# First raw-Bass version of the four-layer conditioned residual stack, with per-engine software pipelining over 128 samples

A Trainium2 kernel in raw Bass, reviewed for correctness before it was run.

## The reference

~~~python
import numpy as np
import jax
import jax.numpy as jnp
def _softmax(x, axis=-1):
    return jax.nn.softmax(x, axis=axis)
def _gelu(x):
    return jax.nn.gelu(x, approximate=True)
def _silu(x):
    return jax.nn.silu(x)
def _sigmoid(x):
    return jax.nn.sigmoid(x)
def _layernorm(x, axis=-1, eps=1e-05):
    m = jnp.mean(x, axis=axis, keepdims=True)
    v = jnp.var(x, axis=axis, keepdims=True)
    return (x - m) / jnp.sqrt(v + eps)
def _scatter_add(tgt, idx, src, axis=0):
    return tgt.at[idx].add(src)
def _segment_sum(src, seg, n):
    return jax.ops.segment_sum(src, seg, n)
kernel_name = 'mk_cond_resid_d4_seqx_r2_0e01d8'
def setup_inputs(seed: int=0):
    np.random.seed(seed)
    _w = jnp.asarray
    def _rec_inputs():
        import jax
        import jax.numpy as jnp
        _rk = jax.random.key(seed)
        x = -0.0003929 + 0.9999 * jax.random.normal(jax.random.fold_in(_rk, 1), (128, 128, 512), jnp.float32)
        _lenS = 128 - jax.random.randint(jax.random.fold_in(_rk, 7), (128,), 0, max(1, 128 // 4) + 1, jnp.int32)
        _lenS2 = 128 - jax.random.randint(jax.random.fold_in(_rk, 8), (128,), 0, max(1, 128 // 4) + 1, jnp.int32)
        itok_B_0_7 = jax.random.randint(jax.random.fold_in(_rk, 11), (128,), 0, 8, jnp.int32)
        condB_deltat = jax.random.uniform(jax.random.fold_in(_rk, 12), (128,), jnp.float32, 0.0, 1.99976)
        itok_B_0_63 = jax.random.randint(jax.random.fold_in(_rk, 13), (128,), 0, 64, jnp.int32)
        itok_B_0_8 = jax.random.randint(jax.random.fold_in(_rk, 14), (128,), 0, 9, jnp.int32)
        return (x, itok_B_0_7, condB_deltat, itok_B_0_63, itok_B_0_8)
    x, itok_B_0_7, condB_deltat, itok_B_0_63, itok_B_0_8 = _rec_inputs()
    def _L0_cond_setup():
        import jax, jax.numpy as jnp
        import numpy as np
        S, O, H = (8, 512, 512)
        B, N = (32, 256)
        key = jax.random.key(seed)
        k1, k2, k3, k4 = jax.random.split(key, 4)
        x = jax.random.normal(k1, (B, N, H), dtype=jnp.float32)
        subject_id = jax.random.randint(k2, (B,), 0, S)
        wbound = jnp.sqrt(2.0 / 6.0) * jnp.sqrt(3.0 / H)
        weight = jax.random.uniform(k3, (S, O, H), minval=-wbound, maxval=wbound, dtype=jnp.float32)
        bbound = 1.0 / jnp.sqrt(H)
        bias = jax.random.uniform(k4, (S, O), minval=-bbound, maxval=bbound, dtype=jnp.float32)
        return {'x': x, 'subject_id': subject_id, 'weight': weight, 'bias': bias}
    _L0_cond_all = _L0_cond_setup()
    _L0_cond_in = {k: v for k, v in _L0_cond_all.items() if k in ('weight', 'bias')}
    del _L0_cond_all
    def _L1_cond_setup():
        import jax, jax.numpy as jnp
        import numpy as np
        B, F, T = (128, 64, 512)
        key = jax.random.key(seed)
        k1, k2, k3, k4 = jax.random.split(key, 4)
        x = jax.random.normal(k1, (B, 2 * F, T), dtype=jnp.float32)
        delta_t = jax.random.uniform(k2, (B,), dtype=jnp.float32, minval=0.5, maxval=2.0)
        amplitudes = jax.random.uniform(k3, (F,), dtype=jnp.float32, minval=0.7, maxval=1.3)
        frequencies = jax.random.uniform(k4, (F,), dtype=jnp.float32, minval=0.0, maxval=2.0 * np.pi)
        return {'x': x, 'delta_t': delta_t, 'amplitudes': amplitudes, 'frequencies': frequencies}
    _L1_cond_all = _L1_cond_setup()
    _L1_cond_in = {k: v for k, v in _L1_cond_all.items() if k in ('amplitudes', 'frequencies')}
    del _L1_cond_all
    def _L2_cond_setup():
        import jax, jax.numpy as jnp
        import numpy as np
        NUM_CATEGORIES = 64
        INPUT_DIM = 512
        HIDDEN_DIM = 512
        B = 128
        S = 64
        key = jax.random.key(seed)
        kx, kc, kw = jax.random.split(key, 3)
        x = jax.random.normal(kx, (B, S, INPUT_DIM), dtype=jnp.float32)
        cat_ids = jax.random.randint(kc, (B,), 0, NUM_CATEGORIES, dtype=jnp.int32)
        W = 0.02 * jax.random.normal(kw, (NUM_CATEGORIES, INPUT_DIM, HIDDEN_DIM), dtype=jnp.float32)
        b = jnp.zeros((NUM_CATEGORIES, HIDDEN_DIM), dtype=jnp.float32)
        return {'x': x, 'cat_ids': cat_ids, 'W': W, 'b': b}
    _L2_cond_all = _L2_cond_setup()
    _L2_cond_in = {k: v for k, v in _L2_cond_all.items() if k in ('W', 'b')}
    del _L2_cond_all
    def _L3_cond_setup():
        import jax, jax.numpy as jnp
        import numpy as np
        LN_EPS = 1e-05
        key = jax.random.key(seed)
        ks = jax.random.split(key, 8)
        B, S, H, A, L = (32, 1024, 512, 128, 10)
        return {'hidden_states': jax.random.normal(ks[0], (B, S, H), dtype=jnp.float32), 'language_ids': jax.random.randint(ks[1], (B,), 0, L, dtype=jnp.int64), 'W1': jax.random.normal(ks[2], (L, H, A), dtype=jnp.float32) * (1.0 / np.sqrt(H)), 'b1': jnp.zeros((L, A), dtype=jnp.float32), 'W2': jax.random.normal(ks[3], (L, A, H), dtype=jnp.float32) * (1.0 / np.sqrt(A)), 'b2': jnp.zeros((L, H), dtype=jnp.float32), 'gamma': jnp.ones((L, H), dtype=jnp.float32), 'beta': jnp.zeros((L, H), dtype=jnp.float32)}
    _L3_cond_all = _L3_cond_setup()
    _L3_cond_in = {k: v for k, v in _L3_cond_all.items() if k in ('W1', 'b1', 'W2', 'b2', 'gamma', 'beta')}
    del _L3_cond_all
    return {'x': x, 'itok_B_0_7': itok_B_0_7, 'condB_deltat': condB_deltat, 'itok_B_0_63': itok_B_0_63, 'itok_B_0_8': itok_B_0_8, 'L0_cond_weight': _L0_cond_in['weight'], 'L0_cond_bias': _L0_cond_in['bias'], 'L1_cond_amplitudes': _L1_cond_in['amplitudes'], 'L1_cond_frequencies': _L1_cond_in['frequencies'], 'L2_cond_W': _L2_cond_in['W'], 'L2_cond_b': _L2_cond_in['b'], 'L3_cond_W1': _L3_cond_in['W1'], 'L3_cond_b1': _L3_cond_in['b1'], 'L3_cond_W2': _L3_cond_in['W2'], 'L3_cond_b2': _L3_cond_in['b2'], 'L3_cond_gamma': _L3_cond_in['gamma'], 'L3_cond_beta': _L3_cond_in['beta']}
def reference(x, itok_B_0_7, condB_deltat, itok_B_0_63, itok_B_0_8, L0_cond_weight, L0_cond_bias, L1_cond_amplitudes, L1_cond_frequencies, L2_cond_W, L2_cond_b, L3_cond_W1, L3_cond_b1, L3_cond_W2, L3_cond_b2, L3_cond_gamma, L3_cond_beta):
    import jax
    import jax.numpy as jnp
    def _L0_cond_ref(x, subject_id, weight, bias):
        import jax, jax.numpy as jnp
        import numpy as np
        S, O, H = (8, 512, 512)
        B, N = (32, 256)
        W = weight[subject_id]
        b = bias[subject_id]
        y = jnp.einsum('bnh,boh->bno', x, W) + b[:, None, :]
        return y
    def _L1_cond_ref(x, delta_t, amplitudes, frequencies):
        import jax, jax.numpy as jnp
        import numpy as np
        B, F, T = (128, 64, 512)
        Bn = x.shape[0]
        Fn = amplitudes.shape[0]
        a = amplitudes[None, :] ** delta_t[:, None]
        ang = frequencies[None, :] * delta_t[:, None]
        c = a * jnp.cos(ang)
        s = a * jnp.sin(ang)
        xr = x.reshape(Bn, Fn, 2, -1)
        x0, x1 = (xr[:, :, 0], xr[:, :, 1])
        out0 = c[..., None] * x0 - s[..., None] * x1
        out1 = s[..., None] * x0 + c[..., None] * x1
        return jnp.stack([out0, out1], axis=2).reshape(x.shape)
    def _L2_cond_ref(x, cat_ids, W, b):
        import jax, jax.numpy as jnp
        import numpy as np
        NUM_CATEGORIES = 64
        INPUT_DIM = 512
        HIDDEN_DIM = 512
        B = 128
        S = 64
        selected_W = W[cat_ids]
        selected_b = b[cat_ids]
        out = jnp.einsum('bsd,bdh->bsh', x, selected_W) + selected_b[:, None, :]
        return out
    def _L3_cond_ref(hidden_states, language_ids, W1, b1, W2, b2, gamma, beta):
        import jax, jax.numpy as jnp
        import numpy as np
        LN_EPS = 1e-05
        w1 = W1[language_ids]
        w2 = W2[language_ids]
        h = jnp.einsum('bsh,bha->bsa', hidden_states, w1) + b1[language_ids][:, None, :]
        h = jax.nn.relu(h)
        adapted = jnp.einsum('bsa,bah->bsh', h, w2) + b2[language_ids][:, None, :]
        x = hidden_states + adapted
        mean = jnp.mean(x, axis=-1, keepdims=True)
        var = jnp.mean(jnp.square(x - mean), axis=-1, keepdims=True)
        normed = (x - mean) * jax.lax.rsqrt(var + LN_EPS)
        return normed * gamma[language_ids][:, None, :] + beta[language_ids][:, None, :]
    x = x + _L0_cond_ref(x, itok_B_0_7, L0_cond_weight, L0_cond_bias)
    x = x + _L1_cond_ref(x, condB_deltat, L1_cond_amplitudes, L1_cond_frequencies)
    x = x + _L2_cond_ref(x, itok_B_0_63, L2_cond_W, L2_cond_b)
    x = x + _L3_cond_ref(x, itok_B_0_8, L3_cond_W1, L3_cond_b1, L3_cond_W2, L3_cond_b2, L3_cond_gamma, L3_cond_beta)
    return x
_drawn_inputs = setup_inputs
def setup_inputs(seed=0):
    import zlib
    import numpy as np
    out = dict(_drawn_inputs(seed))
    spreads = {'L2_cond_b': (0.0, 0.1),
     'L3_cond_b1': (0.0, 0.331),
     'L3_cond_b2': (0.0, 0.1),
     'L3_cond_gamma': (1.0, 0.2),
     'L3_cond_beta': (0.0, 0.1)}
    factors = {}
    for name, (base, spread) in spreads.items():
        noise = np.random.default_rng([zlib.crc32(name.encode()), seed]).standard_normal(out[name].shape)
        drawn = base * np.exp(spread * noise) if base else spread * noise
        out[name] = jnp.asarray(drawn.astype(out[name].dtype))
    for name, factor in factors.items():
        out[name] = (out[name] * factor).astype(out[name].dtype)
    return out
~~~

## The kernel

A first version; none has passed the check yet.

The kernel runs all four conditioned layers for each sample on-chip, overlapping neighbouring samples across the five engines with hand-written semaphores. Layer weights other than the category matrix stay resident in SBUF. The residuals of layers 0 and 2 are folded into the weights by adding an identity, and layer 1 becomes one token-mixing matmul that also transposes the activations. Four samples are peeled at each end, and a loop unrolled by four handles the rest, so buffer slots are static and semaphore targets follow from the sample index.

~~~python
import concourse.bass as bass
from concourse import mybir
from contextlib import ExitStack
fp32 = mybir.dt.float32
i32 = mybir.dt.int32
ALU = mybir.AluOpType
ACT = mybir.ActivationFunctionType
LN_EPS = 1e-5
PI = 3.14159265358979
PI_BELOW = 3.1415925
TWO_PI = (6.28125, 1.9350051879882812e-3, 3.0199159819388e-7)
ROUND = 12582912.0
def conditioned_residual_stack(
    nc: bass.Bass,
    xT: bass.AP,
    subject: bass.AP,
    category: bass.AP,
    language: bass.AP,
    delta_t: bass.AP,
    W0T: bass.AP,
    b0: bass.AP,
    amp_tok: bass.AP,
    freq_tok: bass.AP,
    W2: bass.AP,
    b2: bass.AP,
    W1: bass.AP,
    b1T: bass.AP,
    Wup: bass.AP,
    bup: bass.AP,
    gamma: bass.AP,
    beta: bass.AP,
    out: bass.AP,
):
    B, P, C, N = xT.shape
    S, D = b0.shape
    K = b2.shape[0]
    L, A = b1T.shape[1], b1T.shape[0]
    U = 4
    YB = 4
    LAST = B - 1
    ctx = ExitStack()
    with ctx:
        def sb(name, shape, dt=fp32):
            return ctx.enter_context(nc.sbuf_tensor(name, shape, dt))
        def pb(name, shape):
            return ctx.enter_context(nc.psum_tensor(name, shape, fp32))
        def sem(name):
            return ctx.enter_context(nc.semaphore(name))
        w0_sb = sb("w0_sb", [P, S * C * D])
        w1_sb = sb("w1_sb", [P, L * C * A])
        wup_sb = sb("wup_sb", [A, L * D])
        b0_sb = sb("b0_sb", [P, S * D])
        gamma_sb = sb("gamma_sb", [P, L * D])
        beta_sb = sb("beta_sb", [P, L * D])
        b1_sb = sb("b1_sb", [A, L])
        ids = sb("ids", [1, 3 * B], i32)
        ident = sb("ident", [P, P])
        signed_swap = sb("signed_swap", [N, N])
        cos1 = sb("cos1", [N, B])
        sin1 = sb("sin1", [N, B])
        x_in = [sb(f"x_in{i}", [P, C * N]) for i in range(2)]
        w2_in = [sb(f"w2_in{i}", [P, C * D]) for i in range(2)]
        b2_in = [sb(f"b2_in{i}", [P, D]) for i in range(2)]
        x1 = sb("x1", [N, D])
        diag = sb("diag", [N, N])
        mix = [sb(f"mix{i}", [N, N]) for i in range(2)]
        x2T = sb("x2T", [P, C * N])
        x3 = [sb(f"x3_{i}", [N, D]) for i in range(2)]
        x3beta = [sb(f"x3beta{i}", [N, D]) for i in range(2)]
        x3T = sb("x3T", [P, C * N])
        h = sb("h", [N, A])
        hT = [sb(f"hT{i}", [A, N]) for i in range(2)]
        yb = [sb(f"yb{i}", [N, D]) for i in range(YB)]
        stats = sb("stats", [N, 6])
        mean_var = sb("mean_var", [N, 2])
        var_eps = sb("var_eps", [N, 1])
        eps = sb("eps", [N, 1])
        minus_half = sb("minus_half", [N, 1])
        rstd = sb("rstd", [N, 1])
        dt_sb = x1[:, 0:B]
        ang = x1[:, B:2 * B]
        turns = x1[:, 2 * B:3 * B]
        angle_sin = x1[:, 3 * B:4 * B]
        angle_cos = x3[0][:, 0:B]
        power = x3[0][:, B:2 * B]
        sine = x3[0][:, 2 * B:3 * B]
        cosine = x3[0][:, 3 * B:4 * B]
        cols = stats[:, 0:2]
        ps_l0 = pb("ps_l0", [N, D])
        ps_mix = pb("ps_mix", [P, C * N])
        ps_l2 = pb("ps_l2", [N, D])
        ps_x3T = pb("ps_x3T", [P, C * N])
        ps_h = pb("ps_h", [N, A])
        ps_hT = pb("ps_hT", [A, N])
        ps_up = pb("ps_up", [N, D])
        ids_loaded = sem("ids_loaded")
        small_loaded = sem("small_loaded")
        w0_loaded = sem("w0_loaded")
        b0_loaded = sem("b0_loaded")
        l3_loaded = sem("l3_loaded")
        x_loaded = [sem(f"x_loaded{i}") for i in range(2)]
        w2_loaded = [sem(f"w2_loaded{i}") for i in range(2)]
        b2_loaded = [sem(f"b2_loaded{i}") for i in range(2)]
        yb_loaded = [sem(f"yb_loaded{i}") for i in range(YB)]
        out_stored = [sem(f"out_stored{i}") for i in range(YB)]
        zeroed = sem("zeroed")
        consts_made = sem("consts_made")
        w0_folded = sem("w0_folded")
        power_made = sem("power_made")
        chained = sem("chained")
        angles_reduced = sem("angles_reduced")
        trig_made = sem("trig_made")
        coef_made = sem("coef_made")
        l0_done = sem("l0_done")
        mix_done = sem("mix_done")
        l2_done = sem("l2_done")
        x3T_done = sem("x3T_done")
        h_done = sem("h_done")
        hT_done = sem("hT_done")
        up_done = sem("up_done")
        x1_made = sem("x1_made")
        diag_made = sem("diag_made")
        mix_made = sem("mix_made")
        x2T_made = sem("x2T_made")
        w2_folded = sem("w2_folded")
        x3_made = sem("x3_made")
        x3T_made = sem("x3T_made")
        h_made = sem("h_made")
        hT_made = sem("hT_made")
        x3bias_made = sem("x3bias_made")
        x3beta_made = sem("x3beta_made")
        y_made = sem("y_made")
        stats_made = sem("stats_made")
        mean_made = sem("mean_made")
        var_eps_made = sem("var_eps_made")
        rstd_made = sem("rstd_made")
        scaled_made = sem("scaled_made")
        out_made = sem("out_made")
        block = ctx.enter_context(nc.Block())
        def subject_of(eng, s):
            return eng.value_load(ids[0:1, bass.ds(s, 1)], min_val=0, max_val=S - 1)
        def category_of(eng, s):
            return eng.value_load(ids[0:1, bass.ds(B + s, 1)], min_val=0, max_val=K - 1)
        def language_of(eng, s):
            return eng.value_load(ids[0:1, bass.ds(2 * B + s, 1)], min_val=0, max_val=L - 1)
        def diagonal_of(tile):
            return bass.AP(tile[:, :].tensor, 0, [[C * D, P], [D + P, C], [1, P]])
        def over_samples(eng, step):
            for s in range(U):
                step(s, s, s)
            with nc.Fori(U, B - U, U, engines=[eng.engine]) as i:
                for j in range(U):
                    step(i + j, U, j)
            for j in range(U):
                step(B - U + j, B - U + j, j)
        @block.sync
        def _(sp):
            for n, row in enumerate((subject, category, language)):
                sp.dma_start(ids[0:1, n * B:(n + 1) * B], row).then_inc(ids_loaded, 16)
            sp.dma_start(dt_sb, delta_t.partition_broadcast(N)).then_inc(small_loaded, 16)
            sp.dma_start(cols[:, 0:1], amp_tok).then_inc(small_loaded, 16)
            sp.dma_start(cols[:, 1:2], freq_tok).then_inc(small_loaded, 16)
            sp.dma_start(x_in[0][:, :], xT[0].rearrange("p c n -> p (c n)")).then_inc(x_loaded[0], 16)
            sp.dma_start(b0_sb[:, :], b0.rearrange("s d -> (s d)").partition_broadcast(P)).then_inc(b0_loaded, 16)
            sp.dma_start(w0_sb[:, :], W0T.rearrange("p s c d -> p (s c d)")).then_inc(w0_loaded, 16)
            sp.wait_ge(ids_loaded, 48)
            def step(s, k, j):
                cat = category_of(sp, s)
                if k >= 2:
                    sp.wait_ge(l2_done, s - 1)
                sp.dma_start(w2_in[j % 2][:, :], W2[bass.ds(cat, 1)].rearrange("o p c d -> p (o c d)"))\
                    .then_inc(w2_loaded[j % 2], 16)
                if k >= 2:
                    sp.wait_ge(x3_made, s - 1)
                sp.dma_start(b2_in[j % 2][:, :], b2[bass.ds(cat, 1)].rearrange("o d -> (o d)").partition_broadcast(P))\
                    .then_inc(b2_loaded[j % 2], 16)
                if k == 0:
                    for dst, src in ((w1_sb, W1.rearrange("p l c a -> p (l c a)")),
                                     (wup_sb, Wup.rearrange("p l d -> p (l d)")),
                                     (b1_sb, b1T),
                                     (gamma_sb, gamma.rearrange("l d -> (l d)").partition_broadcast(P)),
                                     (beta_sb, beta.rearrange("l d -> (l d)").partition_broadcast(P))):
                        sp.dma_start(dst[:, :], src).then_inc(l3_loaded, 16)
                if k >= YB:
                    sp.wait_ge(out_made, s - YB + 1)
                    sp.dma_start(out[bass.ds(s - YB, 1)].rearrange("o n d -> n (o d)"), yb[j % YB][:, :])\
                        .then_inc(out_stored[j % YB], 16)
                if k < LAST:
                    if k >= 1:
                        sp.wait_ge(l0_done, s)
                    sp.dma_start(x_in[(j + 1) % 2][:, :], xT[bass.ds(s + 1, 1)].rearrange("o p c n -> p (o c n)"))\
                        .then_inc(x_loaded[(j + 1) % 2], 16)
                lang = language_of(sp, s)
                if k >= YB:
                    sp.wait_ge(out_stored[j % YB], (s - j) * (16 // YB))
                sp.dma_start(yb[j % YB][:, :], bup[bass.ds(lang, 1)].rearrange("o d -> (o d)").partition_broadcast(P))\
                    .then_inc(yb_loaded[j % YB], 16)
            over_samples(sp, step)
            for s in range(B - YB, B):
                sp.wait_ge(out_made, s + 1)
                sp.dma_start(out[s], yb[s % YB][:, :]).then_inc(out_stored[s % YB], 16)
            for b in range(YB):
                sp.wait_ge(out_stored[b], 16 * (B // YB))
        @block.gpsimd
        def _(pool):
            pool.memset(ident[:, :], 0.0).then_inc(zeroed, 1)
            pool.memset(signed_swap[:, :], 0.0).then_inc(zeroed, 1)
            pool.memset(minus_half[:, :], -0.5).then_inc(zeroed, 1)
            pool.memset(eps[:, :], LN_EPS).then_inc(zeroed, 1)
            pool.wait_ge(zeroed, 4)
            pool.affine_select(out=ident[:, :], in_=ident[:, :], compare_op=ALU.not_equal, fill=1.0,
                               base=0, pattern=[[-1, P]], channel_multiplier=1).then_inc(consts_made, 1)
            pairs = signed_swap[:, :].rearrange("p (f e) -> p e f", e=2)
            pool.affine_select(out=pairs[:, 1], in_=pairs[:, 1], compare_op=ALU.not_equal, fill=1.0,
                               base=0, pattern=[[-2, N // 2]], channel_multiplier=1).then_inc(consts_made, 1)
            pool.affine_select(out=pairs[:, 0], in_=pairs[:, 0], compare_op=ALU.not_equal, fill=-1.0,
                               base=-1, pattern=[[-2, N // 2]], channel_multiplier=1).then_inc(consts_made, 1)
            pool.wait_ge(small_loaded, 48)
            pool.tensor_tensor(power, cols[:, 0:1].broadcast_to([N, B]), dt_sb, ALU.pow).then_inc(power_made, 1)
            pool.wait_ge(consts_made, 3)
            w0_v = w0_sb[:, :].rearrange("p (s c d) -> p s c d", s=S, c=C)
            for c in range(C):
                blk = w0_v[:, :, c, c * P:(c + 1) * P]
                if c == 0:
                    pool.wait_ge(w0_loaded, 16)
                pool.tensor_tensor(blk, blk, ident[:, :].unsqueeze(1).broadcast_to([P, S, P]), ALU.add)\
                    .then_inc(w0_folded, 1)
            pool.wait_ge(l3_loaded, 80)
            def fold(s, k, j):
                diagonal = diagonal_of(w2_in[j % 2])
                pool.wait_ge(w2_loaded[j % 2], (s - j) * 8 + 16 * (j // 2) + 16)
                pool.tensor_tensor(diagonal, diagonal, ident[:, :].unsqueeze(1).broadcast_to([P, C, P]), ALU.add)\
                    .then_inc(w2_folded, 1)
            def inverse_deviation(s):
                pool.wait_ge(mean_made, s + 1)
                pool.tensor_tensor(var_eps[:, :], mean_var[:, 1:2], eps[:, :], ALU.add).then_inc(var_eps_made, 1)
                pool.wait_ge(var_eps_made, s + 1)
                pool.tensor_tensor(rstd[:, :], var_eps[:, :], minus_half[:, :], ALU.pow).then_inc(rstd_made, 1)
            fold(0, 0, 0)
            def step(s, k, j):
                if k < LAST:
                    fold(s + 1, k + 1, j + 1)
                lang = language_of(pool, s)
                pool.wait_ge(yb_loaded[j % YB], (s - j) * (16 // YB) + 16)
                pool.wait_ge(x3_made, s + 1)
                pool.tensor_tensor(yb[j % YB][:, :], x3[j % 2][:, :], yb[j % YB][:, :], ALU.add)\
                    .then_inc(x3bias_made, 1)
                if k >= 2:
                    pool.wait_ge(out_made, s - 1)
                pool.tensor_tensor(x3beta[j % 2][:, :], x3[j % 2][:, :], beta_sb[:, bass.ds(lang * D, D)], ALU.add)\
                    .then_inc(x3beta_made, 1)
                if k >= 1:
                    inverse_deviation(s - 1)
            over_samples(pool, step)
            inverse_deviation(LAST)
        @block.scalar
        def _(act):
            act.wait_ge(angles_reduced, 1)
            act.activation(sine, angle_sin, ACT.Sin).then_inc(trig_made, 1)
            act.wait_ge(angles_reduced, 2)
            act.activation(cosine, angle_cos, ACT.Sin).then_inc(trig_made, 1)
            act.wait_ge(coef_made, 2)
            act.wait_ge(consts_made, 3)
            act.wait_ge(l3_loaded, 80)
            def make_diag(s, k):
                if k >= 1:
                    act.wait_ge(mix_made, s)
                act.activation(diag[:, :], ident[:, :], ACT.Copy, scale=cos1[:, bass.ds(s, 1)])\
                    .then_inc(diag_made, 1)
            def evacuate_mix(s, k):
                act.wait_ge(mix_done, s + 1)
                if k >= 1:
                    act.wait_ge(l2_done, s)
                act.activation(x2T[:, :], ps_mix[:, :], ACT.Copy).then_inc(x2T_made, 1)
            make_diag(0, 0)
            evacuate_mix(0, 0)
            def step(s, k, j):
                if k < LAST:
                    make_diag(s + 1, k + 1)
                act.wait_ge(x3T_done, s + 1)
                if k >= 1:
                    act.wait_ge(h_done, s)
                act.activation(x3T[:, :], ps_x3T[:, :], ACT.Copy).then_inc(x3T_made, 1)
                if k < LAST:
                    evacuate_mix(s + 1, k + 1)
                lang = language_of(act, s)
                act.wait_ge(hT_done, s + 1)
                if k >= 2:
                    act.wait_ge(up_done, s - 1)
                act.activation(hT[j % 2][:, :], ps_hT[:, :], ACT.Relu, bias=b1_sb[:, bass.ds(lang, 1)])\
                    .then_inc(hT_made, 1)
            over_samples(act, step)
        @block.vector
        def _(dve):
            chain = [0]
            def link(ins):
                chain[0] += 1
                ins.then_inc(chained, 1)
                dve.wait_ge(chained, chain[0])
            dve.wait_ge(small_loaded, 48)
            link(dve.tensor_scalar(ang, dt_sb, cols[:, 1:2], None, ALU.mult))
            for red, shift in ((angle_sin, 0.0), (angle_cos, 0.25)):
                link(dve.tensor_scalar(turns, ang, 0.5 / PI, shift, ALU.mult, ALU.add))
                link(dve.tensor_scalar(turns, turns, ROUND, None, ALU.add))
                link(dve.tensor_scalar(turns, turns, ROUND, None, ALU.subtract))
                link(dve.scalar_tensor_tensor(out=red, in0=turns, scalar=-TWO_PI[0], in1=ang,
                                              op0=ALU.mult, op1=ALU.add))
                for part in TWO_PI[1:]:
                    link(dve.scalar_tensor_tensor(out=red, in0=turns, scalar=-part, in1=red,
                                                  op0=ALU.mult, op1=ALU.add))
                link(dve.tensor_scalar(red, red, shift * 2 * PI, None, ALU.add))
                dve.tensor_scalar(red, red, PI_BELOW, -PI_BELOW, ALU.min, ALU.max).then_inc(angles_reduced, 1)
            dve.wait_ge(power_made, 1)
            dve.wait_ge(trig_made, 2)
            dve.tensor_tensor(sin1[:, :], power, sine, ALU.mult).then_inc(coef_made, 1)
            link(dve.tensor_tensor(cosine, power, cosine, ALU.mult))
            dve.tensor_scalar(cos1[:, :], cosine, 1.0, None, ALU.add).then_inc(coef_made, 1)
            dve.wait_ge(coef_made, 2)
            dve.wait_ge(consts_made, 3)
            dve.wait_ge(b0_loaded, 16)
            dve.wait_ge(l3_loaded, 80)
            def make_mix(s, k, j):
                dve.wait_ge(diag_made, s + 1)
                if k >= 2:
                    dve.wait_ge(mix_done, s - 1)
                dve.scalar_tensor_tensor(out=mix[j % 2][:, :], in0=signed_swap[:, :], scalar=sin1[:, bass.ds(s, 1)],
                                         in1=diag[:, :], op0=ALU.mult, op1=ALU.add).then_inc(mix_made, 1)
            def finish_l0(s, k):
                sub = subject_of(dve, s)
                dve.wait_ge(l0_done, s + 1)
                if k >= 1:
                    dve.wait_ge(mix_done, s)
                dve.tensor_tensor(x1[:, :], ps_l0[:, :], b0_sb[:, bass.ds(sub * D, D)], ALU.add).then_inc(x1_made, 1)
            def finish_l2(s, k, j):
                dve.wait_ge(b2_loaded[j % 2], (s - j) * 8 + 16 * (j // 2) + 16)
                dve.wait_ge(l2_done, s + 1)
                if k >= 2:
                    dve.wait_ge(x3T_done, s - 1)
                    dve.wait_ge(x3beta_made, s - 1)
                dve.tensor_tensor(x3[j % 2][:, :], ps_l2[:, :], b2_in[j % 2][:, :], ALU.add).then_inc(x3_made, 1)
            def finish_h(s, k):
                dve.wait_ge(h_done, s + 1)
                if k >= 1:
                    dve.wait_ge(hT_done, s)
                dve.tensor_copy(h[:, :], ps_h[:, :]).then_inc(h_made, 1)
            def normalise(s, j):
                lang = language_of(dve, s)
                y = yb[j % YB]
                dve.wait_ge(up_done, s + 1)
                dve.wait_ge(x3bias_made, s + 1)
                dve.tensor_tensor(y[:, :], ps_up[:, :], y[:, :], ALU.add).then_inc(y_made, 1)
                dve.wait_ge(y_made, s + 1)
                dve.bn_stats(stats[:, :], y[:, :]).then_inc(stats_made, 1)
                dve.wait_ge(coef_made, 2)
                dve.wait_ge(stats_made, s + 1)
                dve.bn_aggr(mean_var[:, :], stats[:, :]).then_inc(mean_made, 1)
                dve.wait_ge(mean_made, s + 1)
                dve.scalar_tensor_tensor(out=y[:, :], in0=y[:, :], scalar=mean_var[:, 0:1],
                                         in1=gamma_sb[:, bass.ds(lang * D, D)],
                                         op0=ALU.subtract, op1=ALU.mult).then_inc(scaled_made, 1)
                dve.wait_ge(rstd_made, s + 1)
                dve.wait_ge(scaled_made, s + 1)
                dve.wait_ge(x3beta_made, s + 1)
                dve.scalar_tensor_tensor(out=y[:, :], in0=y[:, :], scalar=rstd[:, 0:1], in1=x3beta[j % 2][:, :],
                                         op0=ALU.mult, op1=ALU.add).then_inc(out_made, 1)
            make_mix(0, 0, 0)
            finish_l0(0, 0)
            def step(s, k, j):
                finish_l2(s, k, j)
                if k < LAST:
                    make_mix(s + 1, k + 1, j + 1)
                    finish_l0(s + 1, k + 1)
                finish_h(s, k)
                if k >= 1:
                    normalise(s - 1, j - 1)
            over_samples(dve, step)
            normalise(LAST, LAST)
        @block.tensor
        def _(pe):
            def l0(s, k, j, sub, chunks):
                if chunks[0] == 0:
                    pe.wait_ge(x_loaded[j % 2], (s - j) * 8 + 16 * (j // 2) + 16)
                    if k >= 1:
                        pe.wait_ge(x1_made, s)
                for c in chunks:
                    mm = pe.matmul(ps_l0[:, :], x_in[j % 2][:, c * N:(c + 1) * N],
                                   w0_sb[:, bass.ds(sub * (C * D) + c * D, D)], start=(c == 0), stop=(c == C - 1))
                if chunks[-1] == C - 1:
                    mm.then_inc(l0_done, 1)
            def rotate(s, k, j):
                pe.wait_ge(x1_made, s + 1)
                pe.wait_ge(mix_made, s + 1)
                if k >= 1:
                    pe.wait_ge(x2T_made, s)
                for c in range(C):
                    mm = pe.matmul(ps_mix[:, c * N:(c + 1) * N], x1[:, c * P:(c + 1) * P], mix[j % 2][:, :],
                                   start=True, stop=True)
                mm.then_inc(mix_done, 1)
            def l2(s, k, j):
                pe.wait_ge(x2T_made, s + 1)
                pe.wait_ge(w2_folded, s + 1)
                if k >= 1:
                    pe.wait_ge(x3_made, s)
                for c in range(C):
                    mm = pe.matmul(ps_l2[:, :], x2T[:, c * N:(c + 1) * N], w2_in[j % 2][:, c * D:(c + 1) * D],
                                   start=(c == 0), stop=(c == C - 1))
                mm.then_inc(l2_done, 1)
            def transpose_x3(s, k, j):
                pe.wait_ge(x3_made, s + 1)
                if k >= 1:
                    pe.wait_ge(x3T_made, s)
                for c in range(C):
                    mm = pe.transpose(ps_x3T[:, c * N:(c + 1) * N], x3[j % 2][:, c * P:(c + 1) * P], ident[:, :])
                mm.then_inc(x3T_done, 1)
            def down(s, k, lang):
                pe.wait_ge(x3T_made, s + 1)
                if k >= 1:
                    pe.wait_ge(h_made, s)
                for c in range(C):
                    mm = pe.matmul(ps_h[:, :], x3T[:, c * N:(c + 1) * N],
                                   w1_sb[:, bass.ds(lang * (C * A) + c * A, A)], start=(c == 0), stop=(c == C - 1))
                mm.then_inc(h_done, 1)
            def transpose_h(s, k):
                pe.wait_ge(h_made, s + 1)
                if k >= 1:
                    pe.wait_ge(hT_made, s)
                pe.transpose(ps_hT[:, :], h[:, :], ident[:, :]).then_inc(hT_done, 1)
            def up(s, k, j, lang):
                pe.wait_ge(hT_made, s + 1)
                if k >= 1:
                    pe.wait_ge(y_made, s)
                pe.matmul(ps_up[:, :], hT[j % 2][:, :], wup_sb[:, bass.ds(lang * D, D)], start=True, stop=True)\
                    .then_inc(up_done, 1)
            pe.wait_ge(ids_loaded, 48)
            pe.wait_ge(w0_folded, C)
            pe.wait_ge(consts_made, 3)
            l0(0, 0, 0, subject_of(pe, 0), range(C))
            rotate(0, 0, 0)
            l2(0, 0, 0)
            pe.wait_ge(l3_loaded, 80)
            def step(s, k, j):
                if k < LAST:
                    sub = subject_of(pe, s + 1)
                    l0(s + 1, k + 1, j + 1, sub, range(0, C // 2))
                transpose_x3(s, k, j)
                if k < LAST:
                    l0(s + 1, k + 1, j + 1, sub, range(C // 2, C))
                lang = language_of(pe, s)
                down(s, k, lang)
                if k < LAST:
                    rotate(s + 1, k + 1, j + 1)
                transpose_h(s, k)
                if k >= 1:
                    up(s - 1, k - 1, j - 1, language_of(pe, s - 1))
                if k < LAST:
                    l2(s + 1, k + 1, j + 1)
            over_samples(pe, step)
            up(LAST, LAST, LAST, language_of(pe, LAST))
def kernel(**inputs):
    import numpy as _np
    import concourse.bacc as _bacc
    from concourse import mybir as _mybir
    from concourse.bass_utils import run_bass_kernel_spmd as _run
    a = {name: _np.asarray(v) for name, v in inputs.items()}
    x = a["x"]
    B, N, D = x.shape
    P = 128
    C = D // P
    def feature_major(w):
        n, _, cols = w.shape
        return w.reshape(n, C, P, cols).transpose(0, 2, 1, 3)
    arrays = {
        "xT": feature_major(x.transpose(0, 2, 1)),
        "subject": a["itok_B_0_7"].reshape(1, B),
        "category": a["itok_B_0_63"].reshape(1, B),
        "language": a["itok_B_0_8"].reshape(1, B),
        "delta_t": a["condB_deltat"].reshape(1, B),
        "W0T": feature_major(a["L0_cond_weight"].transpose(0, 2, 1)).transpose(1, 0, 2, 3),
        "b0": a["L0_cond_bias"],
        "amp_tok": _np.repeat(a["L1_cond_amplitudes"], 2).reshape(N, 1),
        "freq_tok": _np.repeat(a["L1_cond_frequencies"], 2).reshape(N, 1),
        "W2": feature_major(a["L2_cond_W"]),
        "b2": a["L2_cond_b"],
        "W1": feature_major(a["L3_cond_W1"]).transpose(1, 0, 2, 3),
        "b1T": a["L3_cond_b1"].transpose(1, 0),
        "Wup": a["L3_cond_W2"].transpose(1, 0, 2),
        "bup": a["L3_cond_b2"],
        "gamma": a["L3_cond_gamma"],
        "beta": a["L3_cond_beta"],
    }
    nc = _bacc.Bacc("TRN2", target_bir_lowering=False, num_devices=1,
                     dynamic_dma_scratch_size=1024)
    args = []
    for name in arrays:
        arrays[name] = _np.ascontiguousarray(arrays[name])
        args.append(nc.dram_tensor(name, arrays[name].shape, _mybir.dt.from_np(arrays[name].dtype),
                                   kind="ExternalInput").ap())
    args.append(nc.dram_tensor("out", (B, N, D), fp32, kind="ExternalOutput").ap())
    conditioned_residual_stack(nc, *args)
    r = _run(nc, [arrays], core_ids=[0])
    return r.results[0]["out"]
~~~

## The check

The check is the build for the chip, then a run in the instruction-level simulator with its race detector on. The run must end, and the outputs must be finite and agree with the reference within bounds. The ways it can end:

A. it passes
B. a data race: two accesses to the same memory (SBUF, PSUM or DRAM) that nothing orders, a PSUM bank conflict among them
C. a semaphore race: a wait that different increments can meet, or an increment or clear that is not ordered with a wait and can change what the wait sees
D. deadlock or hang: instructions wait on each other for ever, whether the build finds the cycle, the simulator stops, or the run times out
E. NaN or inf turns up in an output or on the way
F. wrong values: finite, but they differ from the reference by more than the check allows
G. a read of memory that was never written or still holds another tile's data, or an access out of bounds
H. the build refuses the kernel: no space, an operand or instruction that the hardware rules do not allow, or a check of the builder such as low-precision accumulation
I. the chip stops the program with an error

## The review, before the run

**Slots and counts.** The peeled head, the loop (`i` = 4..120) and the tail all keep `j = s mod 4`. Two-slot DMA waits use `(s - j) * 8 + 16 * (j // 2) + 16`. For `s=2` that is 32, the second load of slot 0; a look-ahead call with `j=4` gives `8*base + 48`, also right. The `yb` waits give `4*base + 16`. The store wait `(s - j) * (16 // YB)` counts `base/4` earlier stores. The final wait is 512 = 16 × 32, matching 31 stores in the steps plus one at the end. Negative slots (`j-1 = -1`) wrap correctly. Each slot semaphore has at most one DMA in flight. `ids_loaded`, `small_loaded` and `l3_loaded` are waited on at their full totals of 48, 48 and 80.

**Buffer reuse.**
- `x_in` is reloaded after `sp.wait_ge(l0_done, s)`; `w2_in` after `l2_done >= s-1`; `b2_in` after `x3_made >= s-1`.
- `x1` waits for `mix_done >= s`, `x2T` for `l2_done`, `x3T` for `h_done`, `h` for `hT_done`, `hT` for `up_done >= s-1`, and `diag` for `mix_made`.
- `x3` waits for `x3T_done` and `x3beta_made`; the Pool bias read was also awaited in the preceding `normalise`.
- `x3beta` waits for `out_made >= s-1`.
- `mean_var` is overwritten only after DVE waited on `rstd_made` for the previous sample.
- `rstd` is covered by the same `out_made` wait. The tail call `inverse_deviation(LAST)` instead relies on `mean_made >= 128` following sample 126's last DVE instruction in order.

**Aliased setup scratch.** `dt_sb`, `ang`, `turns` and `angle_sin` live in `x1`; the other angle tiles are in `x3[0]`; `cols` is in `stats`. Before reusing them DVE waits on `power_made`, `trig_made >= 2` and `coef_made >= 2`, which covers the Pool, ACT and DVE accesses. The in-place chain is linked step by step.

**Ids.** DVE, ACT and Pool do not wait on `ids_loaded`. They wait on `l3_loaded >= 80`, whose DMAs SP issues after its own `ids_loaded` wait, so the order is transitive.

**PSUM.** Each tile is refilled only after its reader signals: `x1_made`, `x2T_made`, `x3_made`, `x3T_made`, `h_made`, `hT_made`, `y_made`. The `ps_l0` group stays open across the x3 transposes, but they write another tensor. The Trainium skill's page "PSUM — Partial Sum Buffer" makes the start flag clear bits per bank, so this needs one bank per tensor; seven tensors fit in eight banks if allocation is bank-granular.

**Deadlock.** PE step `s` needs `fold(s+1)`, which needs SP's step `s+1` load, whose own wait is `l2_done >= s`. SP's `out_made >= s-3` was produced in DVE step `s-3`. Pool's `mean_made >= s` comes from `normalise(s-1)`, whose inputs precede it. Steps 0, 1 and the tail also close.

**Layouts and numerics.** `signed_swap[2f,2f+1]=1` and `[2f+1,2f]=-1`, used as the right operand, give `-s·x1` and `+s·x0`; `cos1` carries the extra 1. The `D + P` stride hits the weight diagonals. The three-part 2π sums correctly, and the clamp keeps Sin within ±π. Biased variance, eps, gamma, beta and the last residual match the reference. No uninitialised read was found.

**Space.** SBUF sums to about 217,700 bytes per partition. The page "SBUF — State Buffer" in the Trainium skill gives 224 KiB active. With scratch cut to 1024 bytes and no Pool-issued DMA, it fits; with the usual 16 KiB it would not.

**Least trust.** `delta_t.partition_broadcast(N)` starts from `[1, B]`, while every other broadcast is flattened first. If the helper prepends a dimension, the source is `[N, 1, B]` against an `[N, B]` destination with the same elements. Pool `ALU.pow`, dynamic pointer scalars and bank-granular allocation also rest on the builder. Interleaved in-place Pool writes (`pairs`, `w0_v`) are disjoint by element but not by bounding range. `dve.wait_ge(coef_made, 2)` in `normalise` is redundant and harmless.

Chances: A 62%, B 9%, C 3%, D 4%, E 2%, F 4%, G 3%, H 12%, I 1%.

Forecast: A

## The result

The version passed the check.

## Why

The pass agrees with a reading in which every reuse is ordered by a counted wait. It shows that the whole holds, not which wait was close to failing. The slips below are worked out from the code and were not run.

**Category weights.** `w2_in` has three users per sample: an SP load, the Pool fold and the PE matmuls. SP refills a slot only after `sp.wait_ge(l2_done, s - 1)`, so sample `s-2` has been consumed. Pool then waits for `(s - j) * 8 + 16 * (j // 2) + 16`. For sample 6 (base 4, `j=2`) that is 32 + 16 + 16 = 64, the fourth load of slot 0 after samples 0, 2 and 4. With `s - 2` the load could overwrite weights that `l2(s-2)` is still reading. With `s + 1` the load would wait for the matmul that needs it.

**The `yb` ring.** A slot holds first the bias row, then the sum, then the output. SP waits for `out_made`, issues the store, and before the next bias load waits for `sp.wait_ge(out_stored[j % YB], (s - j) * (16 // YB))`. At sample 4 that is 16, one store. The Trainium skill, page "DMA: Bandwidth & Descriptors", says that a shared queue does not order two dependent DMAs and that the full increment is what counts. Without this wait no completion would order the bias row's write after the store's read.

**The DVE and Pool handshake.** DVE step `s` reaches `normalise(s - 1)` and sends `mean_made` before it waits for `rstd_made`. Pool step `s` answers with `inverse_deviation(s - 1)`. Before that, Pool needs `x3_made` of sample `s`, sent earlier in the same DVE step, and `out_made >= s - 1`, sent in DVE step `s-1`. Pool has also issued `fold(s + 1)` by then, so PE's `l2(s + 1)` is not held behind this exchange. No cycle closes.

**Aliased set-up scratch.** `dt_sb`, `ang`, `turns` and `angle_sin` are columns of `x1`; the other angle tiles lie in `x3[0]` and `cols` in `stats`. DVE passes `dve.wait_ge(power_made, 1)` and `dve.wait_ge(trig_made, 2)` before it writes `x1`, `x3` or `stats` as sample data. Those waits cover the Pool and ACT readers, and `link` together with `dve.wait_ge(coef_made, 2)` covers DVE itself.

**Ids.** ACT, DVE and Pool read `ids` without waiting on `ids_loaded`. Their `l3_loaded` wait of 80 suffices because SP issues those five loads after `sp.wait_ge(ids_loaded, 48)`. The detector accepted this indirect order.

**Values.** The mixing matrix is the right operand, so its rows index the source token. The fills of 1.0 at row `2f`, column `2f+1`, and -1.0 at row `2f+1`, column `2f`, give the two rotation signs. Exchanging the fills would turn the rotation the other way. The `+ 1.0` in `cos1` and the two identity folds carry the first three residuals, and `x3beta` carries the last.

**Space.** The SBUF tiles sum to 217,688 bytes per partition, under 229,376. With a 16 KiB reserve only about 212,800 would remain, so the kernel depends on `dynamic_dma_scratch_size=1024`.

**Not settled.** The result shows no error sizes and no addresses. It implies that the `[1, B]` broadcast, Pool `ALU.pow` and the interleaved Pool writes are accepted, but not by what rule. How PSUM was laid out is not shown either.

## On a chip

A simulator pass leaves open how closely the chip's `ACT.Sin` and Pool `ALU.pow` match the simulated values, and whether the real engine and DMA timings reveal an ordering that the detector does not model. This rests on the code, which uses both functions; no chip run is shown.

## The review in hindsight

The forecast was right. What decided it was counting slot semaphores with real numbers, including the look-ahead call with `j=4`, and closing each buffer with a named wait. Two of the doubts it kept, the `[1, B]` broadcast and the interleaved Pool writes, concerned helper and detector rules that the code cannot show, so leaving them as chances was fair.

One statement is too strong: the start flag "needs one bank per tensor". Five of the tensors are a full 2 KiB and fill a bank each. Only `ps_h` and `ps_hT` could share, and their groups never overlap: `transpose_h` waits for `h_made`, and `down` of the next sample waits for an `x3T` copy that ACT issues after it has read `ps_hT`. Tight packing would instead hurt `ps_up`, which would straddle two banks.

The deadlock paragraph is also thin at `mean_made`. "whose inputs precede it" skips that `normalise(s - 1)` sits in DVE step `s`, behind `finish_h(s)`, and that Pool's own earlier waits in step `s` must be met first. The conclusion holds, but a reader has to rebuild that chain.

## What to carry to other kernels

In a hand-synchronised pipeline, write each wait as "the n-th use of this slot" and check it with numbers in the peeled head, the loop, the look-ahead call that crosses a trip, and the tail. When a DMA refills a buffer that another DMA is storing from, waiting for the store's full completion count orders the two. Where a wait is missing, look for an indirect order through another engine before calling it a race. For PSUM, ask which accumulation groups are open together, whether two engines can access one bank at the same time, and whether a tensor crosses a bank, before asking for a bank per tensor.
